# Finer load waits for the output-projection weights on the tensor engine, and a reordered MoE finish that starts the expert-bias product before the expert sum is ready

A Trainium2 kernel in raw Bass, reviewed for correctness before it was run.

## The reference

~~~python
import numpy as np
import jax
import jax.numpy as jnp
def _softmax(x, axis=-1):
    return jax.nn.softmax(x, axis=axis)
def _gelu(x):
    return jax.nn.gelu(x, approximate=True)
def _silu(x):
    return jax.nn.silu(x)
def _sigmoid(x):
    return jax.nn.sigmoid(x)
def _layernorm(x, axis=-1, eps=1e-05):
    m = jnp.mean(x, axis=axis, keepdims=True)
    v = jnp.var(x, axis=axis, keepdims=True)
    return (x - m) / jnp.sqrt(v + eps)
def _scatter_add(tgt, idx, src, axis=0):
    return tgt.at[idx].add(src)
def _segment_sum(src, seg, n):
    return jax.ops.segment_sum(src, seg, n)
kernel_name = 'mk_xattn_ffn_d2_seqx_r8_808389'
def setup_inputs(seed: int=0):
    np.random.seed(seed)
    _w = jnp.asarray
    def _rec_inputs():
        import jax
        import jax.numpy as jnp
        _rk = jax.random.key(seed)
        x = -1.394e-06 + 0.9999 * jax.random.normal(jax.random.fold_in(_rk, 1), (16, 128, 128), jnp.float32)
        _lenS = 128 - jax.random.randint(jax.random.fold_in(_rk, 7), (16,), 0, max(1, 128 // 4) + 1, jnp.int32)
        _lenS2 = 128 - jax.random.randint(jax.random.fold_in(_rk, 8), (16,), 0, max(1, 128 // 4) + 1, jnp.int32)
        _ctx_1024P = jax.random.normal(jax.random.fold_in(_rk, 11), (16, 16, 128), jnp.float32)
        _ctx_1024c = jax.random.dirichlet(jax.random.fold_in(_rk, 511), 0.3 * jnp.ones((16,), jnp.float32), (16, 128))
        _ctx_1024t = jnp.einsum('bsk,bkd->bsd', _ctx_1024c, _ctx_1024P)
        _ctx_1024t = _ctx_1024t * jax.lax.rsqrt(jnp.mean(jnp.square(_ctx_1024t)) + 1e-12) * 0.953939
        ctx_1024 = -0.000292821 + 1.00034 * (_ctx_1024t + 0.3 * jax.random.normal(jax.random.fold_in(_rk, 611), (16, 128, 128), jnp.float32))
        return (x, ctx_1024)
    x, ctx_1024 = _rec_inputs()
    def _L0_xattn_setup():
        import jax, jax.numpy as jnp
        import numpy as np
        NEG_INF = -1e+30
        key = jax.random.key(seed)
        ks = jax.random.split(key, 7)
        B, S, D, H, HD = (2, 256, 128, 16, 64)
        scale = 1.0 / np.sqrt(D)
        return {'keys': jax.random.normal(ks[0], (B, S, D), dtype=jnp.float32), 'queries': jax.random.normal(ks[1], (B, S, D), dtype=jnp.float32), 'values': jax.random.normal(ks[2], (B, S, D), dtype=jnp.float32), 'Wq': jax.random.normal(ks[3], (H, D, HD), dtype=jnp.float32) * scale, 'Wk': jax.random.normal(ks[4], (H, D, HD), dtype=jnp.float32) * scale, 'Wv': jax.random.normal(ks[5], (H, D, HD), dtype=jnp.float32) * scale, 'Wo': jax.random.normal(ks[6], (H * HD, D), dtype=jnp.float32) * scale}
    _L0_xattn_all = _L0_xattn_setup()
    _L0_xattn_in = {k: v for k, v in _L0_xattn_all.items() if k in ('Wq', 'Wk', 'Wv', 'Wo')}
    del _L0_xattn_all
    def _L0_ffn_setup():
        import jax, jax.numpy as jnp
        import numpy as np
        BLOCK = 16
        _GRID = jnp.array([0.0, 0.5, 1.0, 1.5, 2.0, 3.0, 4.0, 6.0], dtype=jnp.float32)
        _MID = jnp.array([0.25, 0.75, 1.25, 1.75, 2.5, 3.5, 5.0], dtype=jnp.float32)
        def fp4_quant_dequant(x):
            shape = x.shape
            xb = x.reshape(shape[:-1] + (shape[-1] // BLOCK, BLOCK))
            scale = jnp.max(jnp.abs(xb), axis=-1, keepdims=True) / 6.0
            scale = jnp.maximum(scale, jnp.float32(1e-12))
            xn = xb / scale
            idx = jnp.searchsorted(_MID, jnp.abs(xn))
            q = _GRID[idx] * jnp.sign(xn) * scale
            return q.reshape(shape)
        def fp4_linear(x, w):
            xq = fp4_quant_dequant(x)
            wq = fp4_quant_dequant(w)
            return jnp.einsum('bsk,nk->bsn', xq, wq)
        key = jax.random.key(seed)
        k1, k2, k3, k4 = jax.random.split(key, 4)
        H, I = (128, 352)
        x = jax.random.normal(k1, (4, 512, H), dtype=jnp.float32)
        w_gate = jax.random.normal(k2, (I, H), dtype=jnp.float32) * 0.02
        w_up = jax.random.normal(k3, (I, H), dtype=jnp.float32) * 0.02
        w_down = jax.random.normal(k4, (H, I), dtype=jnp.float32) * 0.02
        return {'x': x, 'w_gate': w_gate, 'w_up': w_up, 'w_down': w_down}
    _L0_ffn_all = _L0_ffn_setup()
    _L0_ffn_in = {k: v for k, v in _L0_ffn_all.items() if k in ('w_gate', 'w_up', 'w_down')}
    del _L0_ffn_all
    def _L1_xattn_setup():
        import jax, jax.numpy as jnp
        import numpy as np
        HEADS = 16
        DIM_HEAD = 64
        INNER = HEADS * DIM_HEAD
        QUERY_DIM = 128
        CONTEXT_DIM = 128
        TEXT_LEN = 77
        IMG_SCALE = 1.0
        SCALE = DIM_HEAD ** (-0.5)
        def _attend(q, k, v):
            sim = jnp.einsum('bihd,bjhd->bhij', q, k) * SCALE
            attn = jax.nn.softmax(sim, axis=-1)
            out = jnp.einsum('bhij,bjhd->bihd', attn, v)
            B, N, H, D = out.shape
            return out.reshape(B, N, H * D)
        key = jax.random.key(seed)
        ks = jax.random.split(key, 10)
        B, N, Lc = (16, 256, 333)
        x = jax.random.normal(ks[0], (B, N, QUERY_DIM), dtype=jnp.float32)
        context = jax.random.normal(ks[1], (B, Lc, CONTEXT_DIM), dtype=jnp.float32)
        def w(k, din, dout):
            return jax.random.normal(k, (din, dout), dtype=jnp.float32) * din ** (-0.5)
        Wq = w(ks[2], QUERY_DIM, INNER)
        Wk = w(ks[3], CONTEXT_DIM, INNER)
        Wv = w(ks[4], CONTEXT_DIM, INNER)
        Wk_ip = w(ks[5], CONTEXT_DIM, INNER)
        Wv_ip = w(ks[6], CONTEXT_DIM, INNER)
        Wo = w(ks[7], INNER, QUERY_DIM)
        bo = jnp.zeros((QUERY_DIM,), dtype=jnp.float32)
        return {'x': x, 'context': context, 'Wq': Wq, 'Wk': Wk, 'Wv': Wv, 'Wk_ip': Wk_ip, 'Wv_ip': Wv_ip, 'Wo': Wo, 'bo': bo}
    _L1_xattn_all = _L1_xattn_setup()
    _L1_xattn_in = {k: v for k, v in _L1_xattn_all.items() if k in ('Wq', 'Wk', 'Wv', 'Wk_ip', 'Wv_ip', 'Wo', 'bo')}
    del _L1_xattn_all
    def _L1_ffn_setup():
        import jax, jax.numpy as jnp
        import numpy as np
        EMB, HID, E, TOPK = (128, 512, 8, 2)
        key = jax.random.key(seed)
        ks = jax.random.split(key, 10)
        s = 0.02
        return {'x': jax.random.normal(ks[0], (4, 256, EMB), jnp.float32), 'rw1': s * jax.random.normal(ks[1], (EMB, HID), jnp.float32), 'rb1': jnp.zeros((HID,), jnp.float32), 'rw2': s * jax.random.normal(ks[2], (HID, E), jnp.float32), 'rb2': jnp.zeros((E,), jnp.float32), 'w1': s * jax.random.normal(ks[3], (E, EMB, HID), jnp.float32), 'b1': jnp.zeros((E, HID), jnp.float32), 'w2': s * jax.random.normal(ks[4], (E, HID, EMB), jnp.float32), 'b2': jnp.zeros((E, EMB), jnp.float32)}
    _L1_ffn_all = _L1_ffn_setup()
    _L1_ffn_in = {k: v for k, v in _L1_ffn_all.items() if k in ('rw1', 'rb1', 'rw2', 'rb2', 'w1', 'b1', 'w2', 'b2')}
    del _L1_ffn_all
    return {'x': x, 'ctx_1024': ctx_1024, 'L0_xattn_Wq': _L0_xattn_in['Wq'], 'L0_xattn_Wk': _L0_xattn_in['Wk'], 'L0_xattn_Wv': _L0_xattn_in['Wv'], 'L0_xattn_Wo': _L0_xattn_in['Wo'], 'L0_ffn_w_gate': _L0_ffn_in['w_gate'], 'L0_ffn_w_up': _L0_ffn_in['w_up'], 'L0_ffn_w_down': _L0_ffn_in['w_down'], 'L1_xattn_Wq': _L1_xattn_in['Wq'], 'L1_xattn_Wk': _L1_xattn_in['Wk'], 'L1_xattn_Wv': _L1_xattn_in['Wv'], 'L1_xattn_Wk_ip': _L1_xattn_in['Wk_ip'], 'L1_xattn_Wv_ip': _L1_xattn_in['Wv_ip'], 'L1_xattn_Wo': _L1_xattn_in['Wo'], 'L1_xattn_bo': _L1_xattn_in['bo'], 'L1_ffn_rw1': _L1_ffn_in['rw1'], 'L1_ffn_rb1': _L1_ffn_in['rb1'], 'L1_ffn_rw2': _L1_ffn_in['rw2'], 'L1_ffn_rb2': _L1_ffn_in['rb2'], 'L1_ffn_w1': _L1_ffn_in['w1'], 'L1_ffn_b1': _L1_ffn_in['b1'], 'L1_ffn_w2': _L1_ffn_in['w2'], 'L1_ffn_b2': _L1_ffn_in['b2']}
def reference(x, ctx_1024, L0_xattn_Wq, L0_xattn_Wk, L0_xattn_Wv, L0_xattn_Wo, L0_ffn_w_gate, L0_ffn_w_up, L0_ffn_w_down, L1_xattn_Wq, L1_xattn_Wk, L1_xattn_Wv, L1_xattn_Wk_ip, L1_xattn_Wv_ip, L1_xattn_Wo, L1_xattn_bo, L1_ffn_rw1, L1_ffn_rb1, L1_ffn_rw2, L1_ffn_rb2, L1_ffn_w1, L1_ffn_b1, L1_ffn_w2, L1_ffn_b2):
    import jax
    import jax.numpy as jnp
    def _L0_xattn_ref(keys, queries, values, Wq, Wk, Wv, Wo):
        import jax, jax.numpy as jnp
        import numpy as np
        NEG_INF = -1e+30
        B, S, D = keys.shape
        H, _, HD = Wq.shape
        q = jnp.einsum('bsd,hde->bhse', queries, Wq)
        k = jnp.einsum('bsd,hde->bhse', keys, Wk)
        v = jnp.einsum('bsd,hde->bhse', values, Wv)
        scores = jnp.einsum('bhqe,bhke->bhqk', q, k) / jnp.sqrt(jnp.float32(HD))
        tril = jnp.tril(jnp.ones((S, S), dtype=bool))
        scores = jnp.where(tril, scores, NEG_INF)
        attn = jax.nn.softmax(scores, axis=-1)
        out = jnp.einsum('bhqk,bhke->bhqe', attn, v)
        concat = out.transpose(0, 2, 1, 3).reshape(B, S, H * HD)
        return concat @ Wo
    def _L0_ffn_ref(x, w_gate, w_up, w_down):
        import jax, jax.numpy as jnp
        import numpy as np
        BLOCK = 16
        _GRID = jnp.array([0.0, 0.5, 1.0, 1.5, 2.0, 3.0, 4.0, 6.0], dtype=jnp.float32)
        _MID = jnp.array([0.25, 0.75, 1.25, 1.75, 2.5, 3.5, 5.0], dtype=jnp.float32)
        def fp4_quant_dequant(x):
            shape = x.shape
            xb = x.reshape(shape[:-1] + (shape[-1] // BLOCK, BLOCK))
            scale = jnp.max(jnp.abs(xb), axis=-1, keepdims=True) / 6.0
            scale = jnp.maximum(scale, jnp.float32(1e-12))
            xn = xb / scale
            idx = jnp.searchsorted(_MID, jnp.abs(xn))
            q = _GRID[idx] * jnp.sign(xn) * scale
            return q.reshape(shape)
        def fp4_linear(x, w):
            xq = fp4_quant_dequant(x)
            wq = fp4_quant_dequant(w)
            return jnp.einsum('bsk,nk->bsn', xq, wq)
        gate = fp4_linear(x, w_gate)
        y = fp4_linear(x, w_up)
        h = jax.nn.silu(gate) * y
        return fp4_linear(h, w_down)
    def _L1_xattn_ref(x, context, Wq, Wk, Wv, Wk_ip, Wv_ip, Wo, bo):
        import jax, jax.numpy as jnp
        import numpy as np
        HEADS = 16
        DIM_HEAD = 64
        INNER = HEADS * DIM_HEAD
        QUERY_DIM = 128
        CONTEXT_DIM = 128
        TEXT_LEN = 77
        IMG_SCALE = 1.0
        SCALE = DIM_HEAD ** (-0.5)
        def _attend(q, k, v):
            sim = jnp.einsum('bihd,bjhd->bhij', q, k) * SCALE
            attn = jax.nn.softmax(sim, axis=-1)
            out = jnp.einsum('bhij,bjhd->bihd', attn, v)
            B, N, H, D = out.shape
            return out.reshape(B, N, H * D)
        B, N, _ = x.shape
        ctx_txt = context[:, :TEXT_LEN, :]
        ctx_img = context[:, TEXT_LEN:, :]
        q = (x @ Wq).reshape(B, N, HEADS, DIM_HEAD)
        k = (ctx_txt @ Wk).reshape(B, TEXT_LEN, HEADS, DIM_HEAD)
        v = (ctx_txt @ Wv).reshape(B, TEXT_LEN, HEADS, DIM_HEAD)
        out = _attend(q, k, v)
        Li = ctx_img.shape[1]
        k_ip = (ctx_img @ Wk_ip).reshape(B, Li, HEADS, DIM_HEAD)
        v_ip = (ctx_img @ Wv_ip).reshape(B, Li, HEADS, DIM_HEAD)
        out_ip = _attend(q, k_ip, v_ip)
        out = out + IMG_SCALE * out_ip
        return out @ Wo + bo
    def _L1_ffn_ref(x, rw1, rb1, rw2, rb2, w1, b1, w2, b2):
        import jax, jax.numpy as jnp
        import numpy as np
        EMB, HID, E, TOPK = (128, 512, 8, 2)
        B, S, D = x.shape
        logits = jax.nn.silu(jnp.einsum('bsd,dh->bsh', x, rw1) + rb1)
        logits = jnp.einsum('bsh,he->bse', logits, rw2) + rb2
        k_logits, k_index = jax.lax.top_k(logits, TOPK)
        k_prob = jax.nn.softmax(k_logits, axis=-1)
        xf = x.reshape(B * S, D)
        k_index_f = k_index.reshape(B * S, TOPK)
        k_prob_f = k_prob.reshape(B * S, TOPK)
        out = jnp.zeros_like(xf)
        for e in range(E):
            we = jnp.sum(jnp.where(k_index_f == e, k_prob_f, 0.0), axis=-1)
            h = jax.nn.silu(xf @ w1[e] + b1[e]) @ w2[e] + b2[e]
            out = out + we[:, None] * h
        return out.reshape(B, S, D)
    x = x + _L0_xattn_ref(ctx_1024, _layernorm(x, axis=-1), ctx_1024, L0_xattn_Wq, L0_xattn_Wk, L0_xattn_Wv, L0_xattn_Wo)
    x = x + _L0_ffn_ref(_layernorm(x, axis=-1), L0_ffn_w_gate, L0_ffn_w_up, L0_ffn_w_down)
    x = x + _L1_xattn_ref(_layernorm(x, axis=-1), ctx_1024, L1_xattn_Wq, L1_xattn_Wk, L1_xattn_Wv, L1_xattn_Wk_ip, L1_xattn_Wv_ip, L1_xattn_Wo, L1_xattn_bo)
    x = x + _L1_ffn_ref(_layernorm(x, axis=-1), L1_ffn_rw1, L1_ffn_rb1, L1_ffn_rw2, L1_ffn_rb2, L1_ffn_w1, L1_ffn_b1, L1_ffn_w2, L1_ffn_b2)
    return x
_drawn_inputs = setup_inputs
def setup_inputs(seed=0):
    import zlib
    import numpy as np
    out = dict(_drawn_inputs(seed))
    spreads = {'L1_xattn_bo': (0.0, 0.526),
     'L1_ffn_rb1': (0.0, 0.8),
     'L1_ffn_rb2': (0.0, 0.661),
     'L1_ffn_b1': (0.0, 0.8),
     'L1_ffn_b2': (0.0, 0.655)}
    factors = {'L0_ffn_w_gate': 8.0,
     'L0_ffn_w_up': 8.0,
     'L0_ffn_w_down': 8.0,
     'L1_ffn_rw1': 8.0,
     'L1_ffn_rw2': 6.092,
     'L1_ffn_w1': 3.251,
     'L1_ffn_w2': 2.933}
    for name, (base, spread) in spreads.items():
        noise = np.random.default_rng([zlib.crc32(name.encode()), seed]).standard_normal(out[name].shape)
        drawn = base * np.exp(spread * noise) if base else spread * noise
        out[name] = jnp.asarray(drawn.astype(out[name].dtype))
    for name, factor in factors.items():
        out[name] = (out[name] * factor).astype(out[name].dtype)
    return out
~~~

## The kernel before

This version passed the check below.

Parts that the change does not touch are left out, as marked.

~~~python
import math
from contextlib import ExitStack
import concourse.bass as bass
from concourse import mybir
ALU = mybir.AluOpType
ACT = mybir.ActivationFunctionType
AX_X = mybir.AxisListType.X
F32 = mybir.dt.float32
F32R = mybir.dt.float32r
I32 = mybir.dt.int32
U32 = mybir.dt.uint32
P = 128
B, S, D = 16, 128, 128
H, HD = 16, 64
INNER = H * HD
PAIR = 2
GROUPS = B // PAIR
HB = 4
BLOCKS = H // HB
STEPS = BLOCKS * 2
TILES = HB * HD // P
TEXT = 77
FF = 352
FT = [(0, 128), (128, 128), (256, FF - 256)]
QB = 16
E, HID, TOPK = 8, 512, 2
KT_HID = HID // P
QUAD = 4
QUADS = B // QUAD
EPS = 1e-5
NEG = -1e30
MAGIC = 1.5 * 2.0 ** 22
EXPONENT = 0x7F800000
FFN_REST = (2 * PAIR * FF + 2 * 3 * PAIR * FF // QB + 4 * PAIR * D + 4 * FF + len(FT) * D
# ... lines 35 to 37 left out
MOE_COLS = HID + E * HID
def build_program(nc, x, ctx_in, L0_Wq, L0_Wk, L0_Wv, L0_Wo, w_gate, w_up, w_down,
# ... lines 40 to 42 left out
    def sem(name):
        return keep.enter_context(nc.semaphore(name))
    def sbuf(name, shape, dt=F32, mem=None):
        return (mem or keep).enter_context(nc.sbuf_tensor(name, shape, dt))
    def psum_banks(names, mem):
        return [mem.enter_context(nc.psum_tensor(n, [P, 512], F32)) for n in names]
    with keep:
# ... lines 50 to 53 left out
        xnT_lo = sbuf("xnT_lo", [P, B, S], F32R)
        ident = sbuf("ident", [P, P])
        minus_half = sbuf("minus_half", [P, B])
        euler = sbuf("euler", [P, B])
# ... lines 58 to 65 left out
        mem = ExitStack()
        Wo = [sbuf("Wo0", [P, INNER // P, D], F32, mem), None]
        l0_hi = sbuf("l0_hi", [P, 3, INNER], F32R, mem)
        l0_lo = sbuf("l0_lo", [P, 3, INNER], F32R, mem)
# ... lines 70 to 72 left out
        moe_lo = sbuf("moe_lo", [P, MOE_COLS], F32R)
        Wo[1] = sbuf("Wo1", [P, INNER // P, D])
        bo2 = sbuf("bo2", [1, PAIR, D])
        big_raw = sbuf("big_raw", [P, L1_COLS])
# ... lines 77 to 86 left out
        rb2_bc = sbuf("rb2_bc", [P, E])
        b2_sb = sbuf("b2_sb", [E, D])
        mem = ExitStack()
        NQ = PAIR * FF
# ... lines 91 to 110 left out
        gates_dram = nc.dram_tensor("gates_scratch", (E, B, S), F32, kind="Internal").ap()
# ... lines 112 to 120 left out
        QT = [sbuf(f"QT{i}", [P, TILES, PAIR, S], F32, mem) for i in range(2)]
        KT = [sbuf(f"KT{i}", [P, TILES, PAIR, S], F32, mem) for i in range(2)]
        V = [sbuf(f"V{i}", [P, PAIR, HB * HD], F32, mem) for i in range(2)]
# ... lines 124 to 137 left out
        gated = big_raw[:, B * S:B * S + QUAD * S]
        gatesT_q = big_raw[0:E, B * S + QUAD * S:B * S + 2 * QUAD * S]
        accT = sbuf("accT", [P, QUAD, S], F32, mem)
        logits = sbuf("logits", [P, B, E], F32, mem)
        top_val = sbuf("top_val", [P, B, E], F32, mem)
# ... lines 143 to 150 left out
        mem.close()
        mem = ExitStack()
        ps_scores = psum_banks(["ps_s0", "ps_s1"], mem)
        ps_proj = psum_banks(["ps_j0", "ps_j1"], mem)
        ps_pT, ps_heads = psum_banks(["ps_t", "ps_h"], mem)
        pf = psum_banks(["pf0", "pf1"], mem)
        mem.close()
        mem = ExitStack()
        pm_h = psum_banks(["pm_h0", "pm_h1"], mem)
        pm_y = psum_banks(["pm_y0", "pm_y1"], mem)
        pm_b, pm_l = psum_banks(["pm_b", "pm_l"], mem)
        pm_y += psum_banks(["pm_y2", "pm_y3"], mem)
        mem.close()
        s_x = [sem(f"x_loaded{q}") for q in range(QUADS)]
        s_ctx = [sem(f"ctx_loaded{q}") for q in range(QUADS)]
        s_w0 = [sem(f"w0_loaded{i}") for i in range(3)]
        s_big1 = sem("l1_raw_loaded")
        s_small = sem("small_loaded")
        s_const = sem("constants")
        s_split0_hi = sem("l0_hi_ready")
        s_split0_lo = sem("l0_lo_ready")
        s_ctxp = sem("ctx_transposed")
        s_ctx_hi = sem("ctx_hi_ready")
        s_ctx_lo = sem("ctx_lo_ready")
        s_split1 = sem("l1_split")
        s_fz = sem("ffn_pad_zeroed")
        s_fw = [sem(f"ffn_w_loaded{i}") for i in range(3)]
        s_bigm = sem("moe_raw_loaded")
        s_w2 = sem("w2_loaded")
        s_splitm = sem("moe_split")
        s_out = sem("out_stored")
        s_bc = [sem(f"gates_of_expert_loaded{e}") for e in range(E)]
        class Chain:
            def __init__(self, eng, name):
                self.eng, self.sem, self.n = eng, sem(name), 0
            def rebase(self, n):
                self.n = n
            def mark(self, ins):
                ins.then_inc(self.sem, 1)
                self.n = self.n + 1
            def need(self):
                self.eng.wait_ge(self.sem, self.n)
            def link(self, ins):
                ins.then_inc(self.sem, 1)
                self.n = self.n + 1
                self.eng.wait_ge(self.sem, self.n)
        def wait_pos(eng, s, n):
            if not isinstance(n, int) or n > 0:
                eng.wait_ge(s, n)
        SS = {k: sem(k) for k in
# ... lines 201 to 206 left out
        NG = 2 * GROUPS
        SEGS = [[(0, S)], [(0, TEXT), (TEXT, S)]]
# ... lines 209 to 213 left out
        WQ = [l0w(0), l1w("Wq")]
        WK = [[l0w(1)], [l1w("Wk"), l1w("Wk_ip")]]
        WV = [[l0w(2)], [l1w("Wv"), l1w("Wv_ip")]]
        def groups_of(G, g):
            if isinstance(G, int):
                return {k: v if 0 <= v < GROUPS else None
                        for k, v in (("n", G - GROUPS + 3), ("a", G - GROUPS + 2), ("c", G - GROUPS + 1), ("d", G - GROUPS - 1))}
            return {"n": g + 3, "a": g + 2, "c": g + 1, "d": g - 1}
        def trunk(eng, step):
            for s in range(STEPS):
                step(0, 0, s, 0, 0, first=True, f=groups_of(0, 0))
            with eng.Fori(1, GROUPS - 3) as g:
                for s in range(STEPS):
# ... lines 227 to 237 left out
            for G in range(NG - 3, NG):
                for s in range(STEPS if G < NG - 1 else STEPS + 5):
                    f = groups_of(G if s < STEPS else NG, 0)
                    step(G, G - GROUPS, s, 1, 1, last=G == NG - 1, f=f)
        def three_pass(pe, psum, w, w_cols, act_hi, act_lo, start=True, stop=True):
            hi, lo = w
            nc.tensor.matmul(psum, lo[:, w_cols], act_hi, start=start, stop=False)
            nc.tensor.matmul(psum, hi[:, w_cols], act_lo, start=False, stop=False)
            return nc.tensor.matmul(psum, hi[:, w_cols], act_hi, start=False, stop=stop)
        def trunk_tensor(pe):
            def project_q(m, g, hb, lay):
# ... lines 249 to 264 left out
            def project_v(m, G, hb, lay, last):
# ... lines 266 to 270 left out
                for bb in range(PAIR):
                    dst = bank[:, bb * 256:(bb + 1) * 256]
                    n = 0
                    for i, (w_hi, w_lo) in enumerate(WV[lay]):
                        for st, w in ((st_lo, w_hi), (st_hi, w_lo), (st_hi, w_hi)):
                            ins = nc.tensor.matmul(dst, st[i][:, bb, :], w[:, cols], start=(n == 0),
                                                   stop=(n == 3 * len(SEGS[lay]) - 1))
                            n += 1
                ins.then_inc(SS["v_ready"], 1)
            def slot(s, n, a, c, d):
                if s == 2 and c is not None:
# ... lines 282 to 284 left out
                    for b in range(PAIR):
                        for t, (r0, rn) in enumerate(FT):
                            ins = nc.tensor.transpose(pf[b][0:rn, t * S:(t + 1) * S], silu_h[:, b, r0:r0 + rn],
                                                      ident[:, :])
                        ins.then_inc(SS["hT"], 1)
                if s == 0 and a is not None:
                    pe.wait_ge(SS["xq"], a + 1)
                    if isinstance(a, int) and a == 0:
                        pe.wait_ge(SS["w_lo"], 2)
                        pe.wait_ge(SS["w_hi"], 3)
                    wait_pos(pe, SS["h"], a)
                    wait_pos(pe, SS["loD"], a - 3)
                    for b in range(PAIR):
                        ins = nc.tensor.transpose(pf[0][:, b * S:(b + 1) * S], fx[:, b, :], ident[:, :])
                    ins.then_inc(SS["tA"], 1)
                if s == 3 and c is not None:
                    pe.wait_ge(SS["hT_copied"], PAIR * (c + 1))
                    for b in range(PAIR):
                        for t, (r0, rn) in enumerate(FT):
                            ins = nc.tensor.matmul(pf[1][:, b * D:(b + 1) * D], hqT[0:rn, b, t, :], dnT[0:rn, t, :],
                                                   start=(t == 0), stop=(t == len(FT) - 1))
                    ins.then_inc(SS["down"], 1)
                if s in (4, 6) and a is not None:
# ... lines 308 to 314 left out
                    for b in range(PAIR):
                        dst = pf[b][:, 0:FF]
                        nc.tensor.matmul(dst, fqT_lo[:, b, :], guT_hi[:, i, :], start=True, stop=False)
                        nc.tensor.matmul(dst, fqT_hi[:, b, :], guT_lo[:, i, :], start=False, stop=False)
                        ins = nc.tensor.matmul(dst, fqT_hi[:, b, :], guT_hi[:, i, :], start=False, stop=True)
                    ins.then_inc(SS["gate"] if i == 0 else SS["up"], 1)
                if s == 5 and c is not None:
# ... lines 322 to 324 left out
                    for b in range(PAIR):
                        ins = nc.tensor.transpose(pf[1][:, b * S:(b + 1) * S], fy[:, b, :], ident[:, :])
                    ins.then_inc(SS["tC"], 1)
                if s == 7 and d is not None:
# ... lines 329 to 332 left out
                    for b in range(PAIR):
                        ins = nc.tensor.transpose(pf[0][:, b * S:(b + 1) * S], fz[:, b, :], ident[:, :])
                    ins.then_inc(SS["tD"], 1)
            def step(G, g, s, lay, prev, first=False, last=False, nxt=None, f=None):
                n = G * STEPS + s
                nxt = lay if nxt is None else nxt
                if s < STEPS:
# ... lines 340 to 350 left out
                    for t in range(TILES):
                        for bb in range(PAIR):
                            j = t * PAIR + bb
                            ins = nc.tensor.matmul(ps_scores[par][:, j * S:(j + 1) * S], QT[hb % 2][rows, t, bb, :],
                                                   KT[hb % 2][rows, t, bb, :], start=True, stop=True)
                    ins.then_inc(SS["scores_ready"], 1)
                if s % STEPS not in (0, 2, 3, 7):
# ... lines 358 to 375 left out
                if (s >= 2 or not first) and s - 2 < STEPS:
                    pe.wait_ge(SS["probs_ready"], n - 1)
                    wait_pos(pe, SS["pT_copied"], n - 2)
                    for j in range(HB):
                        ins = nc.tensor.transpose(ps_pT[:, j * S:(j + 1) * S], probs[s % 2][:, j, :], ident[:, :])
                    ins.then_inc(SS["pT_ready"], 1)
                if s % 2 == 0 and (s >= 4 or not first) and s < STEPS + 4:
                    mr = G * BLOCKS + (s - 4) // 2
                    hr = ((s - 4) // 2) % BLOCKS
                    pe.wait_ge(SS["pT_copied"], n - 2)
                    pe.wait_ge(SS["v_copied"], mr + 1)
                    wait_pos(pe, SS["x_updated"], mr)
                    for bb in range(PAIR):
                        for t in range(TILES):
                            for par in range(2):
                                i = t * 2 + par
                                ins = nc.tensor.matmul(
                                    ps_heads[par * HD:(par + 1) * HD, (bb * TILES + t) * S:(bb * TILES + t + 1) * S],
                                    V[hr % 2][:, bb, i * HD:(i + 1) * HD],
                                    probsT[(s - 4 + par) % 4][:, t * PAIR + bb, :], start=True, stop=True)
                    ins.then_inc(SS["heads_ready"], 1)
                if s % 2 == 1 and (s >= 5 or not first) and s < STEPS + 4:
                    mr = G * BLOCKS + (s - 5) // 2
                    hr = ((s - 5) // 2) % BLOCKS
                    lr = prev if s < 5 else lay
                    pe.wait_ge(SS["heads_copied"], mr + 1)
                    with_bias = hr == 0 and lr == 1
                    if with_bias:
                        nc.tensor.matmul(ps_heads[:, 0:PAIR * D], ones_row[:, :], bo2[:, :, :],
                                         start=True, stop=False, skip_group_check=True)
                    for bb in range(PAIR):
                        for t in range(TILES):
                            ins = nc.tensor.matmul(ps_heads[:, bb * D:(bb + 1) * D], headsT[:, bb, t, :],
                                                   Wo[lr][:, hr * TILES + t, :],
                                                   start=(t == 0 and not with_bias),
                                                   stop=(t == TILES - 1), skip_group_check=True)
                    ins.then_inc(SS["out_ready"], 1)
                if last and s == 1:
                    bias_transpose(pe)
                if STEPS <= s < STEPS + KT_HID:
                    router_tile(pe, 0, s - STEPS)
            project_q(0, 0, 0, 0)
            project_k(0, 0, 0, 0)
            pe.wait_ge(NS["lo"], QUADS)
            pe.wait_ge(s_ctx_lo, QUADS)
# ... lines 421 to 423 left out
        def trunk_scalar(act):
# ... lines 425 to 455 left out
            def slot(s, n, a, c, d):
# ... lines 457 to 476 left out
                if s == 7 and d is not None:
                    high(d, pf[0], "D")
            def step(G, g, s, lay, prev, first=False, last=False, nxt=None, f=None):
                n = G * STEPS + s
                if s < STEPS:
# ... lines 482 to 529 left out
        def trunk_vector(dve):
# ... lines 531 to 545 left out
            def q_max(qs, src, n):
                chain.mark(nc.vector.tensor_reduce(qs[:, 2, 0:n // QB], src, AX_X, ALU.max,
                                                   apply_absolute_value=True))
            def q_inverse(qs, n):
                sc, inv, amax = (qs[:, i, 0:n // QB] for i in range(3))
# ... lines 551 to 616 left out
            NX, NH = PAIR * D, PAIR * FF
# ... lines 618 to 620 left out
            def slot(s, part, n, a, c, d):
# ... lines 622 to 689 left out
                if a is not None:
# ... lines 691 to 709 left out
                    if at == (7, 2):
                        q_divide(q_scale[1], blocks(q_xn, NH), hv)
            def step(G, g, s, lay, prev, first=False, last=False, nxt=None, f=None):
                n = G * STEPS + s
                def part(i):
# ... lines 715 to 719 left out
                if s == 0:
                    if isinstance(G, int) and G == GROUPS + 1:
                        count["before"] = chain.n
                    if not isinstance(G, int) and lay == 1:
                        count["first"], count["round"] = chain.n, chain.n - count["before"]
                        chain.rebase((g - 2) * count["round"] + count["first"])
                    if isinstance(G, int) and G == NG - 3:
                        chain.rebase(count["first"] + (GROUPS - 5) * count["round"])
                if s % 2 == 0 and (s >= 6 or not first) and s < STEPS + 5:
# ... lines 729 to 732 left out
                if s < STEPS:
# ... lines 734 to 743 left out
                    for i, (k0, k1) in enumerate(SEGS[lay]):
                        ins = nc.vector.tensor_reduce(neg_max[:, s % 4, i, :], src[:, :, k0:k1], AX_X, ALU.max,
                                                      negate=True)
                    ins.then_inc(SS["max_ready"], 1)
                part(0)
# ... lines 749 to 773 left out
        def trunk_gpsimd(pool):
# ... lines 775 to 787 left out
            def slot(s, n, a, c, d):
# ... lines 789 to 792 left out
                if s == 6 and d is not None:
                    rstd_of(d, 2, "D")
            def step(G, g, s, lay, prev, first=False, last=False, nxt=None, f=None):
                n = G * STEPS + s
                nxt = lay if nxt is None else nxt
# ... lines 798 to 812 left out
                if s == s_copy:
                    if isinstance(g, int) and g == 0:
                        pool.wait_ge(loaded, 16 * n_loads)
                        if lay == 1:
# ... lines 817 to 825 left out
                    pool.wait_ge(SS["v_ready"], (G + 1) * BLOCKS)
                    if nxt != lay:
                        for st in (st_hi, st_lo):
                            nc.gpsimd.memset(st[0][:, :, TEXT:S].bitcast(F32), 0.0)
                            nc.gpsimd.memset(st[1][:, :, 0:TEXT].bitcast(F32), 0.0)
                    stage(G + 1, 0 if nxt != lay else g + 1, nxt)
            stage(0, 0, 0)
            trunk(pool, step)
            slot(6, None, None, None, GROUPS - 1)
        MS = {k: sem(f"m_{k}") for k in
              ("rh", "r_silu", "lg", "lg_copied", "top", "exp", "gates", "gT", "gT_copied", "gT_quad", "gT_stored",
               "w2_hi", "w2_lo", "eh", "e_silu", "e_hi", "e_lo", "y", "y_gated", "y_summed", "out_ready", "x_final",
               "bias", "bias_copied", "dif")}
        RH = slice(0, HID)
        def expert_cols(e, k):
            return slice(HID + e * HID + k * P, HID + e * HID + (k + 1) * P)
        def bias_transpose(pe):
            nb = E * KT_HID + KT_HID
            pe.wait_ge(s_small, 16 * 9)
            pe.wait_ge(SS["loC"], GROUPS)
            nc.tensor.transpose(pm_y[3][:, 0:nb], bias_rows[:, :], ident[0:nb, 0:nb]).then_inc(MS["bias"], 1)
        def bias_copy(act):
            act.wait_ge(MS["bias"], 1)
            nc.scalar.activation(biasT[:, :], pm_y[3][:, 0:E * KT_HID + KT_HID],
                                 ACT.Copy).then_inc(MS["bias_copied"], 1)
        def router_tile(pe, q, k):
            if isinstance(q, int) and q == 0:
                pe.wait_ge(s_splitm, 2 * GROUPS)
                pe.wait_ge(SS["shifted"], GROUPS * STEPS)
            wait_pos(pe, MS["r_silu"], q * KT_HID + k - 1)
            three_pass(pe, pm_h[k % 2][:, :], (moe_hi, moe_lo), slice(k * P, (k + 1) * P),
                       xnT_hi[:, bass.ds(q * QUAD, QUAD), :],
                       xnT_lo[:, bass.ds(q * QUAD, QUAD), :]).then_inc(MS["rh"], 1)
        def router_silu(act, q, k):
            if isinstance(q, int) and q == 0:
                act.wait_ge(MS["bias_copied"], 1)
            act.wait_ge(MS["rh"], q * KT_HID + k + 1)
# ... lines 863 to 865 left out
        def moe_tensor(pe, slot):
            def router_logits(q, k):
# ... lines 868 to 870 left out
                for b in range(QUAD):
                    ins = nc.tensor.matmul(pm_l[:, b * E:(b + 1) * E], hidT[k][:, b, :], rw2_sb[:, k, :],
                                           start=(k == 0 and b == 0), stop=(k == KT_HID - 1), skip_group_check=True)
                ins.then_inc(MS["lg"], 1)
            pe.wait_ge(SS["x_updated"], NG * BLOCKS)
# ... lines 876 to 888 left out
            def first(q, e, k):
                wait_pos(pe, MS["e_silu"], (q * E + e) * KT_HID + k - 1)
                three_pass(pe, pm_h[k % 2][:, :], (moe_hi, moe_lo), expert_cols(e, k),
                           xnT_hi[:, bass.ds(q * QUAD, QUAD), :],
                           xnT_lo[:, bass.ds(q * QUAD, QUAD), :]).then_inc(MS["eh"], 1)
            def second(q, e, k):
                pe.wait_ge(MS["e_lo"], (q * E + e) * KT_HID + k + 1)
                if isinstance(q, int) and q == 0 and k == 0:
                    pe.wait_ge(MS["w2_lo"], e + 1)
                if k == 0:
                    wait_pos(pe, MS["y_gated"], q * E + e - 3)
                hh, hl = (t[k][:, :, :].rearrange("p b s -> p (b s)") for t in (hid_hi, hid_lo))
                bank = pm_y[e % 4][:, :]
                nc.tensor.matmul(bank, w2_lo[:, e, k, :], hh, start=(k == 0), stop=False)
                nc.tensor.matmul(bank, w2_hi[:, e, k, :], hl, start=False, stop=False)
                nc.tensor.matmul(bank, w2_hi[:, e, k, :], hh, start=False,
                                 stop=(k == KT_HID - 1)).then_inc(MS["y"], 1)
            def finish(q):
                pe.wait_ge(MS["y_summed"], (q + 1) * (E - 1))
                pe.wait_ge(MS["gT_quad"], q + 1)
                wait_pos(pe, MS["x_final"], q)
                for b in range(QUAD):
                    nc.tensor.matmul(pm_l[:, b * D:(b + 1) * D], accT[:, b, :], ident[:, :], start=True, stop=False)
                    ins = nc.tensor.matmul(pm_l[:, b * D:(b + 1) * D], gatesT_q[:, b * S:(b + 1) * S], b2_sb[:, :],
                                           start=False, stop=True)
                ins.then_inc(MS["out_ready"], 1)
            def gates_transpose(q):
                pe.wait_ge(MS["gates"], 1)
                wait_pos(pe, MS["gT_copied"], q)
                for b in range(QUAD):
                    ins = nc.tensor.transpose(pm_b[0:E, b * S:(b + 1) * S], gates[:, q * QUAD + b, :], ident[:, :])
                ins.then_inc(MS["gT"], 1)
            TILES_E = E * KT_HID
            FINISH = 8
            LAG = 3
            def experts(q, is_first=False):
                for i in range(TILES_E):
                    first(q, i // KT_HID, i % KT_HID)
                    j = (i - LAG) % TILES_E
                    if i >= LAG:
                        second(q, j // KT_HID, j % KT_HID)
                    elif not is_first:
                        second(q - 1, j // KT_HID, j % KT_HID)
                    if is_first and i in (8, 11, 14, 17):
                        gates_transpose((i - 8) // 3)
                    if not is_first and i == FINISH:
                        finish(q - 1)
            experts(0, True)
            with pe.Fori(1, QUADS) as q:
                experts(q)
            for j in range(TILES_E - LAG, TILES_E):
                second(QUADS - 1, j // KT_HID, j % KT_HID)
            finish(QUADS - 1)
# ... lines 942 to 975 left out
        def moe_vector(dve, slot):
            for q in range(QUADS):
                dve.wait_ge(MS["lg"], (q + 1) * KT_HID)
                lq = logits[:, bass.ds(q * QUAD, QUAD), :]
                nc.vector.tensor_tensor(lq, pm_l[:, 0:QUAD * E].rearrange("p (b e) -> p b e", b=QUAD),
                                        rb2_bc[:, :].rearrange("p (a e) -> p a e", a=1).broadcast_to([P, QUAD, E]),
                                        ALU.add).then_inc(MS["lg_copied"], 1)
# ... lines 983 to 1024 left out
            def gate(q, e):
# ... lines 1026 to 1029 left out
                if e == 0:
                    wait_pos(dve, MS["out_ready"], q)
                    dst = accT[:, :, :].rearrange("p b s -> p (b s)")
                else:
                    wait_pos(dve, MS["y_summed"], q * (E - 1) + e - 1)
                    dst = gated[:, :]
                nc.vector.tensor_tensor(dst, pm_y[e % 4][:, :], g, ALU.mult).then_inc(MS["y_gated"], 1)
            def add(q, e):
                dve.wait_ge(MS["y_gated"], q * E + e + 1)
                acc = accT[:, :, :].rearrange("p b s -> p (b s)")
                nc.vector.tensor_tensor(acc, acc, gated[:, :], ALU.add).then_inc(MS["y_summed"], 1)
            def quad_gates(q):
                wait_pos(dve, MS["out_ready"], q)
                nc.vector.tensor_copy(gatesT_q, gatesT[:, bass.ds(q * QUAD, QUAD), :]
                                      .rearrange("e b s -> e (b s)")).then_inc(MS["gT_quad"], 1)
            def finish(q):
                dve.wait_ge(MS["out_ready"], q + 1)
                xq = x_sb[:, bass.ds(q * QUAD, QUAD), :]
                nc.vector.tensor_tensor(xq, pm_l[:, :].rearrange("p (b d) -> p b d", b=QUAD), xq,
                                        ALU.add).then_inc(MS["x_final"], 1)
            GATE_LAG = 4
            FIRST = {0: 15, 1: 16, 2: 17, 3: 19}
            TILES_E = E * KT_HID
            def terms(q, i, first):
# ... lines 1054 to 1057 left out
                for e in range(E):
                    at = FIRST[e] if first and e in FIRST else (e + 1) * KT_HID - 1 + GATE_LAG
                    if i == at:
                        gate(q, e)
            def experts(q, first=False):
                for i in range(TILES_E):
                    low(q, i // KT_HID, i % KT_HID)
                    if first and i == 1:
                        gate_indices()
                    if first and i == 5:
                        gate_values()
                    if first and i in (9, 12, 15, 18):
                        gates_copy((i - 9) // 3)
                    if not first:
                        terms(q - 1, TILES_E + i, False)
                        if i == 0:
                            quad_gates(q - 1)
                        if i == FINISH:
                            finish(q - 1)
                    terms(q, i, first)
            FINISH = 10
            experts(0, True)
            with dve.Fori(1, QUADS) as q:
                experts(q)
            for i in range(TILES_E, TILES_E + GATE_LAG + 1):
                terms(QUADS - 1, i, False)
            quad_gates(QUADS - 1)
            finish(QUADS - 1)
        NS = {k: sem(f"norm0_{k}") for k in ("stats", "var", "rstd", "xn", "xnT", "hi", "lo")}
        norm_chain = sem("norm0_chain")
        def quad(q):
            return slice(q * QUAD, (q + 1) * QUAD)
        def setup_tensor(pe):
            pe.wait_ge(s_const, 2)
            for q in range(QUADS):
                pe.wait_ge(NS["xn"], q + 1)
                wait_pos(pe, NS["lo"], q - 1)
                for b in range(QUAD):
                    ins = nc.tensor.transpose(pn[q % 2][:, b * S:(b + 1) * S], xn_sb[q % 2][:, b, :], ident[:, :])
                ins.then_inc(NS["xnT"], 1)
                pe.wait_ge(s_ctx[q], 16)
                for b in range(QUAD):
                    ins = nc.tensor.transpose(pn[2 + q][:, b * S:(b + 1) * S], ctx_sb[:, q * QUAD + b, :], ident[:, :])
                ins.then_inc(s_ctxp, 1)
        def weights_transpose(pe, s):
            if s in (1, 3):
                i = s // 2
                pe.wait_ge(SS["w_quant"], i + 1)
                for t, (r0, rn) in enumerate(FT):
                    ins = nc.tensor.transpose(pf[i][:, r0:r0 + rn], fw_raw[0:rn, i, t, :], ident[0:rn, 0:rn])
                ins.then_inc(SS["wT_ready"], 1)
            if s == 6:
                pe.wait_ge(SS["w_quant"], 3)
                pe.wait_ge(SS["w_lo"], 1)
                for t, (r0, rn) in enumerate(FT):
                    ins = nc.tensor.transpose(pf[0][0:rn, t * P:(t + 1) * P], dw_raw[:, r0:r0 + rn], ident[:, :])
                ins.then_inc(SS["wT_ready"], 1)
        def weights_high(act, s):
# ... lines 1116 to 1197 left out
        @block.sync
        def _(sp):
            for q in range(QUADS):
                sp.dma_start(x_sb[:, quad(q), :], x[quad(q), :, :].rearrange("b s d -> s b d")).then_inc(s_x[q], 16)
            sp.wait_ge(s_fz, 1)
            for i, w in enumerate((w_gate, w_up)):
                sp.dma_start(fw_raw[:, i, 0:2, :],
                             w[0:2 * P, :].rearrange("(t p) n -> p t n", p=P)).then_inc(s_fw[i], 16)
                sp.dma_start(fw_raw[0:FT[2][1], i, 2, :], w[2 * P:FF, :]).then_inc(s_fw[i], 16)
                sp.dma_start(ctx_sb[:, quad(i), :],
                             ctx_in[quad(i), :, :].rearrange("b s d -> s b d")).then_inc(s_ctx[i], 16)
            for q in range(2, QUADS):
                sp.dma_start(ctx_sb[:, quad(q), :],
                             ctx_in[quad(q), :, :].rearrange("b s d -> s b d")).then_inc(s_ctx[q], 16)
            sp.dma_start(dw_raw[:, :], w_down).then_inc(s_fw[2], 16)
            for i, w in enumerate((L0_Wq, L0_Wk, L0_Wv)):
                sp.dma_start(w_raw[i][:, :].rearrange("d (h e) -> d h e", h=H),
                             w.rearrange("h d e -> d h e")).then_inc(s_w0[i], 16)
            sp.dma_start(Wo[0][:, :, :], L0_Wo.rearrange("(t p) n -> p t n", p=P)).then_inc(s_small, 16)
            for name, w in (("Wq", L1_Wq), ("Wk", L1_Wk), ("Wv", L1_Wv), ("Wk_ip", L1_Wk_ip), ("Wv_ip", L1_Wv_ip)):
                sp.dma_start(big_raw[:, L1_W[name]:L1_W[name] + INNER], w).then_inc(s_big1, 16)
            sp.dma_start(Wo[1][:, :, :], L1_Wo.rearrange("(t p) n -> p t n", p=P)).then_inc(s_small, 16)
            sp.dma_start(bias_rows[0:E * KT_HID, :], b1.rearrange("e (k p) -> (e k) p", p=P)).then_inc(s_small, 16)
            sp.dma_start(bias_rows[E * KT_HID:, :], rb1.rearrange("(k p) -> k p", p=P)).then_inc(s_small, 16)
            for bb in range(PAIR):
                sp.dma_start(bo2[:, bb, :], L1_bo.rearrange("(a n) -> a n", a=1)).then_inc(s_small, 16)
            sp.dma_start(rw2_sb[:, :, :], rw2.rearrange("(k p) e -> p k e", p=P)).then_inc(s_small, 16)
            sp.dma_start(rb2_bc[:, :], rb2.rearrange("(a e) -> a e", a=1).broadcast_to([P, E])).then_inc(s_small, 16)
            sp.dma_start(b2_sb[:, :], b2).then_inc(s_small, 16)
            sp.wait_ge(s_split1, 2 * GROUPS)
            sp.dma_start(big_raw[:, 0:HID], rw1).then_inc(s_bigm, 16)
            sp.dma_start(big_raw[:, HID:MOE_COLS].rearrange("d (e n) -> d e n", e=E),
                         w1.rearrange("e d n -> d e n")).then_inc(s_bigm, 16)
            sp.wait_ge(SS["loC"], GROUPS)
            sp.dma_start(w2_sb[:, :, :, :], w2.rearrange("e (k p) n -> p e k n", p=P)).then_inc(s_w2, 16)
            for q in range(QUADS):
                sp.wait_ge(MS["gT_copied"], q + 1)
# ... lines 1235 to 1248 left out
        def _(pool):
            nc.gpsimd.memset(ident[:, :], 0.0).then_inc(s_const, 1)
            nc.gpsimd.memset(fw_raw[:, :, 2, :], 0.0).then_inc(s_fz, 1)
            nc.gpsimd.memset(causal[:, :], 0.0)
# ... lines 1253 to 1256 left out
            pool.wait_ge(s_const, 1)
            nc.gpsimd.affine_select(out=ident[:, :], in_=ident[:, :], compare_op=ALU.not_equal, fill=1.0,
                                    base=0, pattern=[[-1, P]], channel_multiplier=1).then_inc(s_const, 1)
            pool.wait_ge(s_const, 2)
            nc.gpsimd.iota(iota_e[:, :], pattern=[[1, E]], base=0, channel_multiplier=0,
                           allow_small_or_imprecise_dtypes=True)
            nc.gpsimd.affine_select(out=causal[:, :], in_=causal[:, :], compare_op=ALU.is_ge, fill=NEG,
                                    base=0, pattern=[[-1, S]], channel_multiplier=1).then_inc(s_const, 1)
            for q in range(QUADS):
                pool.wait_ge(NS["stats"], q + 1)
                nc.gpsimd.tensor_tensor(rstd[:, quad(q)], rstd[:, quad(q)], minus_half[:, quad(q)],
                                        ALU.pow).then_inc(NS["rstd"], 1)
            pool.wait_ge(s_ctx_lo, QUADS)
            trunk_gpsimd(pool)
            moe_gpsimd(pool)
        @block.scalar
        def _(act):
            nc.scalar.preload_act_table(ACT.Exp)
            setup_scalar(act)
            moe_scalar(act, trunk_scalar(act))
        @block.tensor
        def _(pe):
            setup_tensor(pe)
            pe.wait_ge(NS["lo"], 1)
            pe.wait_ge(s_ctx_lo, 2)
            pe.wait_ge(s_split0_lo, 2)
            pe.wait_ge(s_small, 16 * 9)
            moe_tensor(pe, trunk_tensor(pe))
        @block.vector
        def _(dve):
            dve.wait_ge(s_const, 3)
            slot = trunk_vector(dve)
            dve.wait_ge(s_small, 16 * 9)
            moe_vector(dve, slot)
_INS = ['x', 'ctx_1024', 'L0_xattn_Wq', 'L0_xattn_Wk', 'L0_xattn_Wv', 'L0_xattn_Wo', 'L0_ffn_w_gate', 'L0_ffn_w_up',
        'L0_ffn_w_down', 'L1_xattn_Wq', 'L1_xattn_Wk', 'L1_xattn_Wv', 'L1_xattn_Wk_ip', 'L1_xattn_Wv_ip',
        'L1_xattn_Wo', 'L1_xattn_bo', 'L1_ffn_rw1', 'L1_ffn_rb1', 'L1_ffn_rw2', 'L1_ffn_rb2', 'L1_ffn_w1',
        'L1_ffn_b1', 'L1_ffn_w2', 'L1_ffn_b2']
_OUT = (B, S, D)
def kernel(**inputs):
    import numpy as _np
    import concourse.bacc as _bacc
    from concourse import mybir as _mybir
    from concourse.bass_utils import run_bass_kernel_spmd as _run
    nc = _bacc.Bacc("TRN2", target_bir_lowering=False, num_devices=1)
    arrays, args = {}, []
    for name in _INS:
        a = _np.ascontiguousarray(inputs[name])
        arrays[f"in_{name}_dram"] = a
        args.append(nc.dram_tensor(f"in_{name}_dram", a.shape, _mybir.dt.from_np(a.dtype), kind="ExternalInput").ap())
    args.append(nc.dram_tensor("out_dram", _OUT, _mybir.dt.float32, kind="ExternalOutput").ap())
# ... lines 1308 to 1311 left out
~~~

## The change

The change takes stalls off the tensor engine. The layer-0 output weights get their own semaphore `s_wo0`, so the trunk no longer waits at its start for all nine small loads; each consumer waits just before its first use instead. In the MoE finish, the product of gates and `b2` goes into `pm_l` first, ahead of the wait for `y_summed`, and the summed expert output is then added through the identity matmul. The vector engine copies the last quad's gates earlier, so that this early product is not held up at the kernel's end.

~~~diff
--- before.py
+++ after.py
@@ -165,8 +165,9 @@
         s_ctx = [sem(f"ctx_loaded{q}") for q in range(QUADS)]
         s_w0 = [sem(f"w0_loaded{i}") for i in range(3)]
         s_big1 = sem("l1_raw_loaded")
         s_small = sem("small_loaded")
+        s_wo0 = sem("l0_wo_loaded")
         s_const = sem("constants")
         s_split0_hi = sem("l0_hi_ready")
         s_split0_lo = sem("l0_lo_ready")
         s_ctxp = sem("ctx_transposed")
@@ -398,8 +399,12 @@
                     mr = G * BLOCKS + (s - 5) // 2
                     hr = ((s - 5) // 2) % BLOCKS
                     lr = prev if s < 5 else lay
                     pe.wait_ge(SS["heads_copied"], mr + 1)
+                    if first and s == 5:
+                        pe.wait_ge(s_wo0, 16)
+                    if isinstance(G, int) and G == GROUPS and s == 5:
+                        pe.wait_ge(s_small, 16 * 8)
                     with_bias = hr == 0 and lr == 1
                     if with_bias:
                         nc.tensor.matmul(ps_heads[:, 0:PAIR * D], ones_row[:, :], bo2[:, :, :],
                                          start=True, stop=False, skip_group_check=True)
@@ -840,9 +845,9 @@
         def expert_cols(e, k):
             return slice(HID + e * HID + k * P, HID + e * HID + (k + 1) * P)
         def bias_transpose(pe):
             nb = E * KT_HID + KT_HID
-            pe.wait_ge(s_small, 16 * 9)
+            pe.wait_ge(s_small, 16 * 8)
             pe.wait_ge(SS["loC"], GROUPS)
             nc.tensor.transpose(pm_y[3][:, 0:nb], bias_rows[:, :], ident[0:nb, 0:nb]).then_inc(MS["bias"], 1)
         def bias_copy(act):
             act.wait_ge(MS["bias"], 1)
@@ -903,15 +908,17 @@
                 nc.tensor.matmul(bank, w2_hi[:, e, k, :], hl, start=False, stop=False)
                 nc.tensor.matmul(bank, w2_hi[:, e, k, :], hh, start=False,
                                  stop=(k == KT_HID - 1)).then_inc(MS["y"], 1)
             def finish(q):
-                pe.wait_ge(MS["y_summed"], (q + 1) * (E - 1))
                 pe.wait_ge(MS["gT_quad"], q + 1)
                 wait_pos(pe, MS["x_final"], q)
                 for b in range(QUAD):
-                    nc.tensor.matmul(pm_l[:, b * D:(b + 1) * D], accT[:, b, :], ident[:, :], start=True, stop=False)
-                    ins = nc.tensor.matmul(pm_l[:, b * D:(b + 1) * D], gatesT_q[:, b * S:(b + 1) * S], b2_sb[:, :],
-                                           start=False, stop=True)
+                    nc.tensor.matmul(pm_l[:, b * D:(b + 1) * D], gatesT_q[:, b * S:(b + 1) * S], b2_sb[:, :],
+                                     start=True, stop=False, skip_group_check=True)
+                pe.wait_ge(MS["y_summed"], (q + 1) * (E - 1))
+                for b in range(QUAD):
+                    ins = nc.tensor.matmul(pm_l[:, b * D:(b + 1) * D], accT[:, b, :], ident[:, :],
+                                           start=False, stop=True, skip_group_check=True)
                 ins.then_inc(MS["out_ready"], 1)
             def gates_transpose(q):
                 pe.wait_ge(MS["gates"], 1)
                 wait_pos(pe, MS["gT_copied"], q)
@@ -1079,10 +1086,11 @@
             experts(0, True)
             with dve.Fori(1, QUADS) as q:
                 experts(q)
             for i in range(TILES_E, TILES_E + GATE_LAG + 1):
+                if i == TILES_E:
+                    quad_gates(QUADS - 1)
                 terms(QUADS - 1, i, False)
-            quad_gates(QUADS - 1)
             finish(QUADS - 1)
         NS = {k: sem(f"norm0_{k}") for k in ("stats", "var", "rstd", "xn", "xnT", "hi", "lo")}
         norm_chain = sem("norm0_chain")
         def quad(q):
@@ -1212,9 +1220,9 @@
             sp.dma_start(dw_raw[:, :], w_down).then_inc(s_fw[2], 16)
             for i, w in enumerate((L0_Wq, L0_Wk, L0_Wv)):
                 sp.dma_start(w_raw[i][:, :].rearrange("d (h e) -> d h e", h=H),
                              w.rearrange("h d e -> d h e")).then_inc(s_w0[i], 16)
-            sp.dma_start(Wo[0][:, :, :], L0_Wo.rearrange("(t p) n -> p t n", p=P)).then_inc(s_small, 16)
+            sp.dma_start(Wo[0][:, :, :], L0_Wo.rearrange("(t p) n -> p t n", p=P)).then_inc(s_wo0, 16)
             for name, w in (("Wq", L1_Wq), ("Wk", L1_Wk), ("Wv", L1_Wv), ("Wk_ip", L1_Wk_ip), ("Wv_ip", L1_Wv_ip)):
                 sp.dma_start(big_raw[:, L1_W[name]:L1_W[name] + INNER], w).then_inc(s_big1, 16)
             sp.dma_start(Wo[1][:, :, :], L1_Wo.rearrange("(t p) n -> p t n", p=P)).then_inc(s_small, 16)
             sp.dma_start(bias_rows[0:E * KT_HID, :], b1.rearrange("e (k p) -> (e k) p", p=P)).then_inc(s_small, 16)
@@ -1279,15 +1287,14 @@
             setup_tensor(pe)
             pe.wait_ge(NS["lo"], 1)
             pe.wait_ge(s_ctx_lo, 2)
             pe.wait_ge(s_split0_lo, 2)
-            pe.wait_ge(s_small, 16 * 9)
             moe_tensor(pe, trunk_tensor(pe))
         @block.vector
         def _(dve):
             dve.wait_ge(s_const, 3)
             slot = trunk_vector(dve)
-            dve.wait_ge(s_small, 16 * 9)
+            dve.wait_ge(s_small, 16 * 8)
             moe_vector(dve, slot)
 _INS = ['x', 'ctx_1024', 'L0_xattn_Wq', 'L0_xattn_Wk', 'L0_xattn_Wv', 'L0_xattn_Wo', 'L0_ffn_w_gate', 'L0_ffn_w_up',
         'L0_ffn_w_down', 'L1_xattn_Wq', 'L1_xattn_Wk', 'L1_xattn_Wv', 'L1_xattn_Wk_ip', 'L1_xattn_Wv_ip',
         'L1_xattn_Wo', 'L1_xattn_bo', 'L1_ffn_rw1', 'L1_ffn_rb1', 'L1_ffn_rw2', 'L1_ffn_rb2', 'L1_ffn_w1',
~~~

## The check

The check is the build for the chip, then a run in the instruction-level simulator with its race detector on. The run must end, and the outputs must be finite and agree with the reference within bounds. The ways it can end:

A. it passes
B. a data race: two accesses to the same memory (SBUF, PSUM or DRAM) that nothing orders, a PSUM bank conflict among them
C. a semaphore race: a wait that different increments can meet, or an increment or clear that is not ordered with a wait and can change what the wait sees
D. deadlock or hang: instructions wait on each other for ever, whether the build finds the cycle, the simulator stops, or the run times out
E. NaN or inf turns up in an output or on the way
F. wrong values: finite, but they differ from the reference by more than the check allows
G. a read of memory that was never written or still holds another tile's data, or an access out of bounds
H. the build refuses the kernel: no space, an operand or instruction that the hardware rules do not allow, or a check of the builder such as low-precision accumulation
I. the chip stops the program with an error

## The review, before the run

**Load semaphores.** `s_small` used to count nine loads: `Wo[0]`, `Wo[1]`, two for `bias_rows`, two for `bo2`, `rw2_sb`, `rb2_bc` and `b2_sb`. With `Wo[0]` moved to `s_wo0`, eight remain. The shown waits are all `16 * 8`, the full count, so no partial mix of DMA completions can meet them. A stale `16 * 9` in an omitted line would hang, but no shown consumer suggests one.

**First use of `Wo[0]`.** The out projection runs at odd `s` under `s >= 5 or not first`, so its first trip is `first and s == 5`. There `pe.wait_ge(s_wo0, 16)` stands ahead of the matmuls. Safe.

**First use of `Wo[1]` and `bo2`.** `lr = prev if s < 5 else lay` keeps `G == GROUPS`, `s` 1 and 3 on layer 0. Layer 1 begins at `s == 5`, where the new wait precedes the bias matmul. The vector code rebases its layer-1 loop from `g - 2`, so `G == GROUPS` is an unrolled integer step and the Python test fires. `bias_rows`, `rw2_sb` and `b2_sb` are read later on the same engine.

**What the removed wait also covered.** It ordered PE after those loads. Setup PSUM reuse is covered by `NS["lo"]` and `s_ctx_lo`, and the weight splits by `s_split0_lo`. `sp` issues all these loads before `sp.wait_ge(s_split1, 2 * GROUPS)`, so no cycle appears.

**`quad_gates(QUADS - 1)` moved up.** It waits for `out_ready` >= 3, which PE's `finish(2)` gives at `i == 8` of the last loop trip. That also protects the old `gatesT_q`. No deadlock, and `gatesT_q` does not overlap `gated`.

**`pm_l` ownership.** The early product waits for `gT_quad` and for `x_final` >= q, so the vector read of the previous quad is over. For q = 0, `MS["gates"]` and `gT_quad` follow the logits copies. `accT` is still read only after `y_summed` >= 7(q+1).

**Accumulation in `finish`: the least trusted place.** `pm_l` is one bank: 4 × 128 fp32 = 512 columns = 2 KiB. The old code opened and closed each column block before opening the next. The new code first runs four matmuls with `start=True, stop=False`, then four with `start=False`.

By the PSUM page of the Trainium skill, a starting matmul clears the written-bits of the whole bank on the quadrants it touches, leaves the data, and sets bits only for its own columns. All four outputs cover 128 partitions, so each start hits every quadrant:

- after b=0: bits set on columns 0–127;
- after b=1: only 128–255;
- after b=2: only 256–383;
- after b=3: only 384–511.

The `accT` matmuls then find clear bits for b = 0, 1, 2 and overwrite. Only b = 3 adds. The gates × `b2` term is lost for three of every four batches, in every quad. `skip_group_check=True` silences the check that could have objected.

The kernel itself shows that the simulator clears bank-wide. `router_logits` uses `start=(k == 0 and b == 0)`. For q >= 1, blocks b = 1..3 give right logits only if that single start clears their old bits, and this version passed. The safe form here would likewise be `start=(b == 0)`.

**Size.** `b2` has spread 0.655 and the two gates sum to 1, so the lost term is about 0.5 per element over 12 of 16 batches. That is no rounding matter. Everything stays finite, since the overwriting product is valid data, and no unordered access results because PE writes in order.

Operand shapes are unchanged: `gatesT_q` [8,128] against `b2_sb` [8,128], and `accT` against `ident`.

Chances: A 3%, B 2%, C 1%, D 2%, E 0.5%, F 90%, G 0.5%, H 1%, I 0%.

Forecast: F

## The result

The version gave wrong values.

~~~text
output 0 (16, 128, 128): relative error 6.918e-02 (under 2e-2 is asked for); farthest at (8, 31, 121): 0.035120606422424316 for 2.0481252670288086
~~~

## The repair

A later version passed the same check. Against the failing version:

~~~diff
--- before.py
+++ after.py
@@ -907,19 +907,19 @@
                 nc.tensor.matmul(bank, w2_lo[:, e, k, :], hh, start=(k == 0), stop=False)
                 nc.tensor.matmul(bank, w2_hi[:, e, k, :], hl, start=False, stop=False)
                 nc.tensor.matmul(bank, w2_hi[:, e, k, :], hh, start=False,
                                  stop=(k == KT_HID - 1)).then_inc(MS["y"], 1)
             def finish(q):
                 pe.wait_ge(MS["gT_quad"], q + 1)
                 wait_pos(pe, MS["x_final"], q)
                 for b in range(QUAD):
                     nc.tensor.matmul(pm_l[:, b * D:(b + 1) * D], gatesT_q[:, b * S:(b + 1) * S], b2_sb[:, :],
-                                     start=True, stop=False, skip_group_check=True)
+                                     start=(b == 0), stop=False, skip_group_check=True)
                 pe.wait_ge(MS["y_summed"], (q + 1) * (E - 1))
                 for b in range(QUAD):
                     ins = nc.tensor.matmul(pm_l[:, b * D:(b + 1) * D], accT[:, b, :], ident[:, :],
                                            start=False, stop=True, skip_group_check=True)
                 ins.then_inc(MS["out_ready"], 1)
             def gates_transpose(q):
                 pe.wait_ge(MS["gates"], 1)
                 wait_pos(pe, MS["gT_copied"], q)
                 for b in range(QUAD):
~~~

## Why

The fault is in the first loop of the new `finish(q)`. Each of its four matmuls into `pm_l` carries `start=True, stop=False`, and the second halves of the four sums come only in a later loop with `start=False, stop=True`. So four accumulation groups are open at once in one bank.

`pm_l` is a `[P, 512]` fp32 tensor, which is 2 KiB per partition, one whole bank. Each output is `pm_l[:, b * D:(b + 1) * D]`, 128 columns on all 128 partitions. By the PSUM page of the Trainium skill, a starting matmul clears the written-bits of the whole bank on every 32-partition quadrant it writes, keeps the data, and sets bits only for its own columns.

Counted out for one quad:

- The b = 0 product clears all bits, writes columns 0–127 and sets their bits.
- The b = 1 product clears them again and leaves bits only on 128–255.
- The b = 2 product leaves bits only on 256–383.
- The b = 3 product leaves bits only on 384–511.

All four products of `gatesT_q` and `b2_sb` are now in the bank as data. In the second loop the `accT` matmuls for b = 0, 1 and 2 meet clear bits and overwrite, so the product is lost there. Only b = 3 meets set bits and adds. The vector engine then adds `pm_l` to `x_sb`, and 12 of 16 batches leave without the gate-weighted expert bias.

The reported point fits. Batch 8 is quad 2, b = 0, a block that loses the term. It is off by 2.048 − 0.035 = 2.013. With a spread of 0.655 over the 1024 entries of `b2`, a bias near 2 under a gate near 1 is a plausible extreme. Everything overwritten is valid data, so nothing is NaN and the run ends normally.

The repair changes one expression, `start=True` to `start=(b == 0)`. The b = 0 matmul then clears the bank once. The products for b = 1, 2 and 3 find clear bits, overwrite the data left there and set their own bits. All four `accT` matmuls then find set bits and add. That is a cure of the arithmetic, and the repaired version passed the same check.

The rest of the change has nothing to do with the failure. The split of `s_small` into `s_wo0`, the waits of `16 * 8`, the moved `y_summed` wait and the earlier `quad_gates(QUADS - 1)` all stand unchanged in the passing version. `skip_group_check=True` also stays, so it does not cause the wrong sums. Whether the failing form would have been refused without that argument is not run.

The evidence does not settle how the relative error is computed, so 6.918e-02 cannot be derived from the size of the lost term. Only one output point is printed, so that every fourth batch came out right follows from the bit rule and not from the tool's text.

## On a chip

Yes, it would do the same harm on a chip: the later starts clear the earlier groups' bits, the `accT` matmuls overwrite, and the results are wrong with no error raised. This rests on the PSUM page of the Trainium skill, which reports this case as measured on trn2; this kernel's own chip run is not shown.

## The review in hindsight

The review named the lines, the mechanism and the letter. What decided it was tracing the bits block by block after each start, down to "after b=3: only 384–511", instead of treating the four column blocks as independent because they do not overlap.

The second support was the passing kernel itself. `router_logits` starts only at `k == 0 and b == 0`, and for later quads that gives right logits only if one start also clears the bits of the other blocks' columns. This tied the rule to the simulator before this version was run. The form the review called safe, `start=(b == 0)`, is the repair that passed.

It also judged the new semaphore counts and the earlier gate copy harmless, and the passing version keeps both. Its figure of about 0.5 for the lost term is a typical size; the worst point was about 2.0, which does not conflict with it.

## What to carry to other kernels

When a loop that opens and closes one PSUM sum at a time is split into a loop of starts followed by a loop of adds, check whether the outputs share a bank and quadrants. A start clears the written-bits of the whole bank there, so disjoint columns do not protect a sum that is still open. For sums that are open together there, check that they use disjoint columns, that the one start is on the first matmul issued, and that this matmul covers every quadrant the others write, so that the others overwrite on clear bits. Look hardest where `skip_group_check=True` arrives with the change, and trace the bits by hand there.
